# A change to a kernel

A Trainium2 kernel in Tile for eight cores. Each change is traced through the code before it is run; then its result is given, and at the end why.

## The inputs

From the reference program:

~~~python
kernel_name = 'mk_conv_preact_d2_conv_nchw192_122339'
~~~

The reference program's inputs, by name, type and shape, before any split over the cores:

~~~text
x: bfloat16 [2, 192, 64, 64]
L0_conv_w_qkv: bfloat16 [576, 192]
L0_conv_b_qkv: bfloat16 [576]
L0_conv_w_dw: bfloat16 [576, 1, 3, 3]
L0_conv_b_dw: bfloat16 [576]
L0_conv_w_proj: bfloat16 [192, 192]
L0_conv_b_proj: bfloat16 [192]
L0_conv_temperature: bfloat16 [4, 1, 1]
L1_conv_ln_w: bfloat16 [192]
L1_conv_ln_b: bfloat16 [192]
L1_conv_Wq: bfloat16 [192, 192]
L1_conv_Wk: bfloat16 [192, 192]
L1_conv_Wv: bfloat16 [192, 192]
L1_conv_w1: bfloat16 [1]
L1_conv_w2: bfloat16 [1]
~~~

## The kernel

This version passes the check below. Parts that the changes do not touch are left out, as marked.

~~~python
import numpy as np
import ml_dtypes
import concourse.bass as bass
import concourse.tile as tile
from concourse import mybir
F32 = mybir.dt.float32
BF = mybir.dt.bfloat16
AF = mybir.ActivationFunctionType
ALU = mybir.AluOpType
PSUM = bass.MemoryType.PSUM
ET = mybir.EngineType
C = 192
HD = 48
N = 4096
HC = 96
QC = 1024
EPS = 1e-5
def input_shard_spec():
    return {
        "x": ("core_a", None, None, None),
        "L0_conv_temperature": (("core_b", "hbm"), None, None),
    }
# ... lines 23 to 39 left out
def kernel(tc, ins, outs):
    nc = tc.nc
    V, A, T, G, S = nc.vector, nc.scalar, nc.tensor, nc.gpsimd, nc.sync
# ... lines 43 to 49 left out
    with (
        tc.tile_pool(name="sb", bufs=1) as sb,
# ... lines 52 to 54 left out
    ):
        psc = tc.tile_pool(name="ps", bufs=1, space=PSUM)
        ps = psc.__enter__()
        def mt(name):
            return ps.tile([128, 512], F32, tag="m", name=name, bufs=2)
        def at_(name):
            return ps.tile([128, 512], F32, tag="acc", name=name, bufs=2)
        def st(name):
            return ps.tile([128, 2, 512], F32, tag="S", name=name, bufs=2)
        def mm(out, lhsT, rhs, start=True, stop=True, **kw):
            T.matmul(out, lhsT, rhs, start=start, stop=stop, **kw)
        xs = sb.tile([HC, 2, N], BF, name="xs")
# ... lines 67 to 70 left out
        cb = sb.tile([128, 548], BF, name="cb")
        A.dma_start(out=cb[:], in_=cb_d[:])
        I128 = cb[:, 0:128]
        E64 = cb[:, 128:192]
        M2 = cb[0:112, 192:194]
        DUP = cb[0:48, 194:322]
        wq_sb = sb.tile([HD, 3, C], BF, name="wq_sb")
        for t in range(3):
            A.dma_start(out=wq_sb[:, t, :], in_=inp["L0_conv_w_qkv"][bass.ds(hidx * HD + t * C, HD), :])
        prm = sb.tile([HD, 27], BF, name="prm")
# ... lines 81 to 83 left out
        b24 = sb.tile([24, 128], BF, name="b24")
        G.memset(b24[:], 0.0)
        G.dma_start(out=b24[0:12, 0:48], in_=inp["L0_conv_b_qkv"].rearrange("(r p) -> r p", p=48))
        G.dma_start(out=b24[12:24, 0:48], in_=inp["L0_conv_b_dw"].rearrange("(r p) -> r p", p=48))
        tempb = sb.tile([128, 1], BF, name="tempb")
        A.dma_start(out=tempb[:], in_=inp["L0_conv_temperature"].rearrange("a b c -> (a b c)").partition_broadcast(128))
        wp_sb = sb.tile([HC, 2, C], BF, name="wp_sb")
        S.dma_start(out=wp_sb[:], in_=inp["L0_conv_w_proj"].rearrange("(a p) c -> p a c", a=2))
        bp_sb = sb.tile([HC, 2], BF, name="bp_sb")
        S.dma_start(out=bp_sb[:], in_=inp["L0_conv_b_proj"].rearrange("(a p) -> p a", a=2))
        bdv_sb = sb.tile([HD, 4], BF, name="bdv_sb")
        S.dma_start(out=bdv_sb[:], in_=inp["L0_conv_b_dw"][2 * C:3 * C].rearrange("(h p) -> p h", h=4))
        w1_sb = sb.tile([HC, 3, 2, C], BF, name="w1_sb")
        for i, nme in enumerate(("Wq", "Wk", "Wv")):
            S.dma_start(out=w1_sb[:, i], in_=inp["L1_conv_" + nme].rearrange("(a p) c -> p a c", a=2))
        lnb_row = sb.tile([HC, 2, C], BF, name="lnb_row")
        S.dma_start(out=lnb_row[:, 0, :], in_=inp["L1_conv_ln_w"].partition_broadcast(HC))
        S.dma_start(out=lnb_row[:, 1, :], in_=inp["L1_conv_ln_b"].partition_broadcast(HC))
        lnb_col = sb.tile([HC, 2], BF, name="lnb_col")
        S.dma_start(out=lnb_col[:], in_=inp["L1_conv_ln_b"].rearrange("(a p) -> p a", a=2))
        w12 = sb.tile([128, 2], BF, name="w12")
        S.dma_start(out=w12[:, 0:1], in_=inp["L1_conv_w1"].partition_broadcast(128))
        S.dma_start(out=w12[:, 1:2], in_=inp["L1_conv_w2"].partition_broadcast(128))
        l0c = tc.tile_pool(name="l0", bufs=1)
        l0 = l0c.__enter__()
        l0rc = tc.tile_pool(name="l0r", bufs=2)
        l0r = l0rc.__enter__()
        qkp = l0.tile([128, 66, 66], BF, name="qkp")
        vC = l0.tile([112, 66, 64], BF, name="vC")
        vA = l0.tile([112, 66, 64], BF, name="vA")
        vsb = l0.tile([128, 32, 64], BF, name="vsb")
        qd = l0.tile([128, 4, 2, 512], BF, name="qd")
        kh = l0.tile([128, 4, 512], BF, name="kh")
        warm = l0.tile([128, 512], BF, name="warm")
        V.memset(warm[:], 0.0)
        WTr = sb.tile([HC, 2, 256], BF, name="WTr")
        V.memset(WTr[:], 0.0)
        dgv = sb.tile([112, 6, HD], BF, name="dgv")
# ... lines 122 to 132 left out
        G.memset(vA[64:112, :, 63:64], 0.0)
        def warmup(k, name):
            p = st(name)
            for i in range(k):
                mm(p[:, i % 2, :], warm[:, 0:128], warm[:])
        st0 = sb.tile([HC, 12, 6], F32, name="st0")
        sA = sb.tile([HC, 2, 2], F32, name="sA")
        junk = l0.tile([HC, 1024], BF, name="junk")
        cf = sb.tile([128, 224], F32, name="cf")
        G.tensor_copy(cf[:], cb[:, 322:546])
        D2 = cf[:, 96:98]
        G6 = sb.tile([HC, 3, 96], F32, name="G6")
        for k, f in enumerate((1.0 / 6.0, 0.5 / 6.0, 1.0 / (6.0 * N))):
            G.tensor_scalar(G6[:, k, :], cf[0:96, 0:96], f, 1.0, ALU.mult, ALU.mult)
        cmask = sb.tile([128, 1], F32, name="cmask")
        G.tensor_copy(cmask[:], cb[:, 546:547])
        def bnA(q):
            V.bn_stats(st0[:, q, :], xs[:, 0, q * 512:(q + 1) * 512])
        def actA(q):
            sl = slice(q * 1024, (q + 1) * 1024)
            A.activation(junk[:], xs[:, 1, sl], AF.Identity, accum_out=sA[:, 0, q - 2:q - 1])
            A.activation(junk[:], xs[:, 1, sl], AF.Square, accum_out=sA[:, 1, q - 2:q - 1])
# ... lines 155 to 171 left out
        pp = mt("pprm")
        mm(pp[:, 0:27], DUP, prm[:])
        mm(pp[:, 32:56], b24[:], I128[0:24, 0:24])
        prmd = sb.tile([128, 33], F32, name="prmd")
# ... lines 176 to 180 left out
        dg = sb.tile([128, 9, 64], BF, name="dg")
# ... lines 182 to 189 left out
        absT = sb.tile([128, 1], F32, name="absT")
        tempf = sb.tile([128, 1], F32, name="tempf")
        V.tensor_copy(tempf[:], tempb[:])
        V.scalar_tensor_tensor(absT[:], tempf[:], -1.0, tempf[:], ALU.mult, ALU.max)
        biasq = sb.tile([128, 1], F32, name="biasq")
        biask = sb.tile([128, 1], F32, name="biask")
# ... lines 196 to 200 left out
        def group_fin(p, name):
            g = sb.tile([HC, 2, 2], F32, name=name + "_g")
            V.tensor_copy(g[:].rearrange("p a s -> p (a s)"), p[0:96, 0:4])
            var = sb.tile([HC, 2], F32, name=name + "_v")
            V.tensor_tensor(var[:], g[:, :, 0], g[:, :, 0], ALU.mult)
            V.tensor_tensor(var[:], g[:, :, 1], var[:], ALU.subtract)
            V.tensor_scalar(var[:], var[:], 0.0, EPS, ALU.max, ALU.add)
            A.activation(var[:], var[:], AF.Ln)
            r = sb.tile([HC, 2], F32, name=name + "_r")
            A.activation(r[:], var[:], AF.Exp, scale=-0.5)
            return g[:, :, 0], r
        mv = sb.tile([HC, 2, 2], F32, name="mv")
        mq = sb.tile([HC, 2], F32, name="mq")
# ... lines 214 to 217 left out
        pg = mt("pg0")
# ... lines 219 to 224 left out
        WTs = sb.tile([HC, 2, 256], BF, name="WTs")
        V.tensor_scalar(WTs[:, 0, :], WTr[:, 0, :], r0[:, 0:1], None, ALU.mult)
        A.activation(WTs[:, 1, :], WTr[:, 1, :], AF.Identity, scale=r0[:, 1:2])
        mhl = sb.tile([HC, 2, 2], BF, name="mhl")
# ... lines 229 to 233 left out
        biasqk = sb.tile([128, 1], F32, name="biasqk")
# ... lines 235 to 240 left out
        biasv = sb.tile([128, 1], F32, name="biasv")
        V.tensor_tensor(biasv[:], prmd[:, 29:30], pbv[:, 0:1], ALU.subtract)
        V.tensor_tensor(biasv[:], biasv[:], pbv[:, 1:2], ALU.subtract)
        def pre_qk(c, p=None):
            p = mt(f"pqk{c}")[:] if p is None else p
            for a in range(2):
                mm(p, WTs[:, a, 0:128], xs[:, a, c * 512:(c + 1) * 512], start=(a == 0), stop=(a == 1))
            V.tensor_scalar(qkp[:, 1 + 8 * c:9 + 8 * c, 1:65], p.rearrange("p (r w) -> p r w", r=8), biasqk[:], None, ALU.add)
        def pre_v(c, p=None):
            p = mt(f"pv{c}")[:] if p is None else p
            for a in range(2):
                mm(p, WTs[:, a, 128:256], xs[:, a, c * 512:(c + 1) * 512], start=(a == 0), stop=(a == 1))
            r0_, r1_ = 1 + 8 * c, 9 + 8 * c
            if c < 5:
                A.activation(vC[0:64, r0_:r1_, :], p[0:64, :].rearrange("p (r w) -> p r w", r=8), AF.Identity, bias=biasv[0:64])
            else:
                V.tensor_scalar(vC[0:64, r0_:r1_, :], p[0:64, :].rearrange("p (r w) -> p r w", r=8), biasv[0:64], None, ALU.add)
            G.tensor_copy(vC[64:112, r0_ - 1:r1_ - 1, :], vC[0:48, r0_:r1_, :])
            G.tensor_copy(vA[0:64, r0_:r1_, 1:64], vC[0:64, r0_:r1_, 0:63])
            G.tensor_copy(vA[64:112, r0_:r1_, 0:63], vC[0:48, r0_:r1_, 1:64])
        dws = {}
        def dw_taps(i, ks):
            if 0 in ks:
                dws[i] = (mt(f"dq{i}"), mt(f"dk{i}"))
            pq, pk = dws[i]
            for k in ks:
                dy, dx = k // 3, k % 3
                for c in range(2):
                    r = (2 * i + c) * 8 + dy
                    for (pp_, p0) in ((pq, 0), (pk, 64)):
                        mm(pp_[64 * c:64 * c + 64, :], dg[p0:p0 + 48, k, :], qkp[p0:p0 + 48, r:r + 8, dx:dx + 64],
                           start=(k == 0), stop=(k == 8))
        def dw_ev(i):
            pq, pk = dws.pop(i)
            qr = l0r.tile([128, 512], BF, name="qr")
            kr = l0r.tile([128, 512], BF, name="kr")
            if i == 0:
                A.activation(kr[:], pk[:], AF.Identity, bias=biask[:])
            V.tensor_scalar(qr[:], pq[:], biasq[:], None, ALU.add)
            if i > 0:
                V.tensor_scalar(kr[:], pk[:], biask[:], None, ALU.add)
            sq = l0r.tile([128, 2, 512], BF, name="sq")
            V.tensor_tensor(sq[:, 0, :], qr[:], qr[:], ALU.mult)
            V.tensor_tensor(sq[:, 1, :], kr[:], kr[:], ALU.mult)
            dws[i] = (qr, kr, sq)
        def dw_norm(i):
            qr, kr, sq = dws[i]
            pn = mt(f"pn{i}")
            for w in range(2):
                for t in range(4):
                    o = w * 8 + t * 2
                    mm(pn[:, o:o + 2], sq[0:112, w, t * 128:(t + 1) * 128], M2)
            rn = l0r.tile([128, 16], F32, name="rn")
            V.tensor_scalar(rn[:], pn[:, 0:16], 1e-24, None, ALU.max)
            dws[i] = (qr, kr, rn)
        def dw_rn(i):
            qr, kr, rn = dws[i]
            A.activation(rn[:], rn[:], AF.Ln, scale=float(2 ** 24))
            A.activation(rn[:], rn[:], AF.Exp, scale=-0.5)
            V.tensor_scalar(rn[:, 0:8], rn[:, 0:8], float(2 ** 12), None, ALU.mult)
            V.tensor_scalar(rn[:, 8:16], rn[:, 8:16], float(2 ** 12), tempf[:], ALU.mult, ALU.mult)
            R = l0r.tile([128, 16, 64], BF, name="R")
            V.tensor_copy(R[:, 8:16], rn[:, 8:16].unsqueeze(2).to_broadcast([128, 8, 64]))
            V.memset(R[:, 8:16, 48:49], 1.0)
            G.tensor_copy(R[:, 0:8], rn[:, 0:8].unsqueeze(2).to_broadcast([128, 8, 64]))
            G.memset(R[:, 0:8, 48:49], 1.0)
            dws[i] = (qr, kr, R)
        def dw_scale(i):
            qr, kr, R = dws.pop(i)
            for w, raw in ((1, kr), (0, qr)):
                pbc = mt(f"pbc{i}_{w}")
                for t in range(4):
                    o = w * 8 + t * 2
                    mm(pbc[:, t * 128:(t + 1) * 128], R[:, o:o + 2, :].rearrange("p a b -> p (a b)"), I128)
                if w == 0:
                    V.tensor_tensor(qd[:, i, 0, :], raw[:], pbc[:], ALU.mult)
                    V.tensor_copy(qd[0:64, i, 1, :], qd[64:128, i, 0, :])
                    V.tensor_copy(qd[64:128, i, 1, :], qd[0:64, i, 0, :])
                else:
                    V.tensor_tensor(kh[:, i, :], raw[:], pbc[:], ALU.mult)
        def dw_v(i, half):
            if half == 0:
                dws["v", i] = mt(f"dv{i}")
            pv = dws["v", i]
            for t in range(4 * half, 4 * half + 4):
                r = (8 * i + t) * 2
                for k, (src, dr) in enumerate(((vC, 0), (vC, 2), (vA, 0), (vA, 1), (vA, 2))):
                    mm(pv[:, t * 48:(t + 1) * 48], src[:, r + dr:r + dr + 2, :], dgv[:, k, :], start=(k == 0), stop=(k == 4))
            if half == 1:
                dws.pop(("v", i))
                V.tensor_copy(vsb[:, 8 * i:8 * i + 8, 0:48], pv[:, 0:384].rearrange("p (t c) -> p t c", t=8))
        acc_of, s_of, e_of = {}, {}, {}
        def avlag(n):
            vi = SEQ[n][0]
            m = n - VFIRST[vi]
            if vi == 0:
                return 2
            return {0: 5, 1: 4, 2: 4, 3: 3, 4: 3}.get(m, 2)
        def emitS(n):
            vi, g, i, t, par = SEQ[n]
            s = st(f"s{n}")
            s_of[n] = s
            for c in range(2):
                for r in range(2):
                    mm(s[64 * c:64 * c + 64, r, :],
                       kh[64 * r:64 * r + 49, i, t * 128 + 64 * c:t * 128 + 64 * c + 64],
                       qd[64 * r:64 * r + 49, g, par, :])
        def emitE(n):
            s = s_of.pop(n)
            e = l0r.tile([128, 1024], BF, name="e", bufs=7)
            e_of[n] = e
            sf = s[:].rearrange("p a b -> p (a b)")
            A.activation(e[:], sf, AF.Exp)
# ... lines 354 to 366 left out
        WpT = sb.tile([128, 4, C], BF, name="WpT")
        bpp = sb.tile([HC, 2], F32, name="bpp")
        Xcm = sb.tile([97, 2, N], BF, name="Xcm")
        xsq = sb.tile([HC, 2, N], BF, name="xsq")
        Xtm = sb.tile([128, 32, 194], BF, name="Xtm")
        G.memset(Xtm[:, :, 96:97], 1.0)
        G.memset(Xtm[:, :, 193:194], 1.0)
        gram = sb.tile([HC, 2, 97], F32, name="gram")
        def prep_proj(a):
            for hh in range(2):
                p = mt(f"wpt{a}{hh}")
                for h2 in range(2):
                    h = hh * 2 + h2
                    for r in (0, 64):
                        mm(p[r:r + 48, h2 * 96:h2 * 96 + 96], wp_sb[:, a, h * 48:(h + 1) * 48], I128[0:96, 0:96])
                for r in (0, 64):
                    V.tensor_copy(WpT[r:r + 48, 2 * hh:2 * hh + 2, a * HC:(a + 1) * HC], p[r:r + 48, 0:192].rearrange("p (h c) -> p h c", h=2))
        def prep_projb():
            p = mt("pbp")
            for a in range(2):
                for h in range(4):
                    mm(p[0:96, a:a + 1], WpT[0:48, h, a * HC:(a + 1) * HC], bdv_sb[:, h:h + 1], start=(h == 0), stop=(h == 3))
            V.tensor_tensor(bpp[:], p[0:96, 0:2], bp_sb[:], ALU.add)
        fin = {}
        s2g = [l0.tile([128, 512], F32, name=f"s2_{g}") for g in range(4)]
        seen = set()
        def fin_acc(vi):
            g = VIS[vi][0]
            acc = acc_of.pop(vi)
            if g in seen:
                V.tensor_tensor(s2g[g][:], s2g[g][:], acc[0][:], ALU.add)
            else:
                V.tensor_copy(s2g[g][:], acc[0][:])
            seen.add(g)
            V.tensor_tensor(s2g[g][:], s2g[g][:], acc[1][:], ALU.add)
        def fin_den(g):
            s2 = s2g[g]
            pd = mt(f"pd{g}")
            for t in range(4):
                mm(pd[:, 2 * t:2 * t + 2], s2[:, t * 128:(t + 1) * 128], D2)
            rd = l0r.tile([128, 8], F32, name="rd")
            V.reciprocal(rd[:], pd[:, 0:8])
            Rd = l0r.tile([128, 8, 64], BF, name="Rd")
            V.tensor_copy(Rd[:], rd[:].unsqueeze(2).to_broadcast([128, 8, 64]))
            fin[g] = Rd
        def fin_send(g):
            s2, Rd = s2g[g], fin[g]
            pr_ = mt(f"prd{g}")
            for t in range(4):
                mm(pr_[:, t * 128:(t + 1) * 128], Rd[:, 2 * t:2 * t + 2, :].rearrange("p a b -> p (a b)"), I128)
            at = l0r.tile([128, 512], BF, name="at")
            V.tensor_tensor(at[:], s2[:], pr_[:], ALU.mult)
            ag = l0r.tile([128, 8, 512], BF, name="ag")
            with tc.collective(replica_groups=[list(range(8))], shared_outs=[ag[:]], sems=1) as cc:
                (recv,) = cc.sems
                inc = cc.remote_dma_broadcast_einops(ag[:], at[:], remote_sem=recv, repeat="R p f -> S p R f")
                cc.wait_inc(recv, inc, acquire=[ag[:]])
            fin[g] = ag
        def fin_my(g):
            ag = fin[g]
            my = l0r.tile([128, 4, 512], BF, name="my")
            if g < 3:
                G.tensor_copy(my[:], ag[:, bass.ds(bidx * 4, 4), :])
            else:
                V.tensor_copy(my[:, 0:1], ag[:, bass.ds(bidx * 4, 1), :])
                A.copy(my[:, 3:4], ag[:, bass.ds(bidx * 4 + 3, 1), :])
                V.tensor_copy(my[:, 1:3], ag[:, bass.ds(bidx * 4 + 1, 2), :])
            fin[g] = my
        def fin_proj(g, a):
            my = fin[g]
            mk = at_ if g == 3 and a == 1 else mt
            p = [mk(f"pp{g}{a}{c}")[:] for c in range(2)]
            for h in range(4):
                for c in range(2):
                    mm(p[c][0:96, :], WpT[64 * c:64 * c + 48, h, a * HC:(a + 1) * HC],
                       my[64 * c:64 * c + 48, h, :],
                       start=(h == 0), stop=(h == 3 and not (g == 3 and c == 1)))
            for c in range(2):
                ch = 2 * g + c
                sl = slice(ch * 512, (ch + 1) * 512)
                if g == 3 and c == 1:
                    mm(p[c][0:96, :], I128[0:96, 0:96], xs[:, a, sl], start=False, stop=True)
                    A.activation(Xcm[0:96, a, sl], p[c][0:96, :], AF.Identity, bias=bpp[:, a:a + 1])
                    A.activation(xsq[:, a, sl], Xcm[0:96, a, sl], AF.Square)
                else:
                    V.scalar_tensor_tensor(Xcm[0:96, a, sl], p[c][0:96, :], bpp[:, a:a + 1], xs[:, a, sl], ALU.add, ALU.add)
                    G.tensor_tensor(xsq[:, a, sl], Xcm[0:96, a, sl], Xcm[0:96, a, sl], ALU.mult)
        def fin_tr(g, k):
            p = mt(f"px{g}{k}")
            j0 = g * 8 + 2 * k
            for t in range(2):
                j = j0 + t
                for a in range(2):
                    mm(p[:, t * 192 + a * 96:t * 192 + a * 96 + 96], Xcm[0:96, a, j * 128:(j + 1) * 128], I128[0:96, 0:96])
            o = Xtm[:, j0:j0 + 2, :].rearrange("p t (a c) -> p (t a) c", a=2)[:, :, 0:96]
            i_ = p[:, 0:384].rearrange("p (ta c) -> p ta c", ta=4)
            if g == 3 and k % 2 == 1:
                A.copy(o, i_)
            else:
                V.tensor_copy(o, i_)
        def fin_gram(g):
            p = mt(f"gr{g}")
            for j in range(g * 8, g * 8 + 8):
                mm(p[0:96, 0:97], Xtm[:, j, 0:96], Xtm[:, j, 0:97], start=(j == g * 8), stop=False, skip_group_check=True)
                mm(p[0:96, 97:194], Xtm[:, j, 97:193], Xtm[:, j, 97:194], start=False, stop=(j == g * 8 + 7), skip_group_check=True)
            pv_ = p[0:96, 0:194].rearrange("p (a c) -> p a c", a=2)
            if g == 3:
                gram_sums(pv_, e1s)
            elif g == 0:
                V.tensor_copy(gram[:], pv_)
            else:
                V.tensor_tensor(gram[:], gram[:], pv_, ALU.add)
        e1p = sb.tile([HC, 2, 2], F32, name="e1p")
        e1s = sb.tile([HC, 2, 2], F32, name="e1s")
        def gram_sums(src, dst):
            gtmp = sb.tile([HC, 2, 96], F32, name="gtmp" + ("p" if dst is e1p else "s"))
            V.tensor_tensor(gtmp[:], src[:, :, 0:96], I128[0:96, 0:96].unsqueeze(1).to_broadcast([96, 2, 96]), ALU.mult)
            V.tensor_copy(dst[:, :, 0:1], src[:, :, 96:97])
            V.reduce_sum(dst[:, :, 1], gtmp[:], axis=mybir.AxisListType.X)
        def stat_prev():
            gram_sums(gram[:], e1p)
        Wc = sb.tile([HC, 3, 2, C], BF, name="Wc")
        M1T = sb.tile([HC, 2, 2, 97], BF, name="M1T")
        M1Z = sb.tile([HC, 2, C], BF, name="M1Z")
        WvT = sb.tile([HC, 2, C], BF, name="WvT")
        qb = sb.tile([HC, 2, 2], F32, name="qb")
        qbb = sb.tile([HC, 2, 2], BF, name="qbb")
        czq = sb.tile([97, 2], F32, name="czq")
        czb = sb.tile([HC, 2], BF, name="czb")
        WvTh = sb.tile([97, 2, C], BF, name="WvTh")
        ab = sb.tile([128, 2], F32, name="ab")
        tmpw = sb.tile([HC, 2, C], F32, name="tmpw")
        def prep_ab():
            e12 = sb.tile([128, 2], F32, name="e12")
            mx = sb.tile([128, 1], F32, name="mx")
            V.tensor_tensor(mx[:], w12[:, 0:1], w12[:, 1:2], ALU.max)
            V.tensor_scalar(e12[:], w12[:], mx[:], None, ALU.subtract)
            A.activation(e12[:], e12[:], AF.Exp)
            V.tensor_tensor(mx[:], e12[:, 0:1], e12[:, 1:2], ALU.add)
            V.reciprocal(mx[:], mx[:])
            V.tensor_scalar(ab[:], e12[:], mx[:], None, ALU.mult)
        sm = sb.tile([HC, 2], F32, name="sm")
        def prep_w(i):
            V.tensor_tensor(tmpw[:], w1_sb[:, i], lnb_row[:, 0:1, :].to_broadcast([HC, 2, C]), ALU.mult)
            V.reduce_sum(sm[:], tmpw[:], axis=mybir.AxisListType.X)
            V.tensor_scalar(sm[:], sm[:], 1.0 / C, None, ALU.mult)
            V.tensor_tensor(Wc[:, i], tmpw[:], sm[:].unsqueeze(2).to_broadcast([HC, 2, C]), ALU.subtract)
            if i < 2:
                V.tensor_tensor(tmpw[:], w1_sb[:, i], lnb_row[:, 1:2, :].to_broadcast([HC, 2, C]), ALU.mult)
                V.reduce_sum(qb[:, i, :], tmpw[:], axis=mybir.AxisListType.X)
                V.tensor_copy(qbb[:, i, :], qb[:, i, :])
        def prep_m():
            for (dst, l, r_) in (("T", 0, 1), ("Z", 1, 0)):
                p = mt("pm" + dst)
                for cc_ in range(2):
                    for d in range(2):
                        mm(p[0:96, cc_ * 192:(cc_ + 1) * 192], Wc[:, l, d, cc_ * HC:(cc_ + 1) * HC], Wc[:, r_, d, :], start=(d == 0), stop=(d == 1))
                if dst == "T":
                    V.tensor_copy(M1T[:].rearrange("p a b c -> p (a b) c")[:, :, 0:96], p[0:96, 0:384].rearrange("p (k c) -> p k c", k=4))
                else:
                    V.tensor_copy(M1Z[:].rearrange("p a c -> p (a c)"), p[0:96, 0:384])
# ... lines 528 to 542 left out
        def prep_v():
# ... lines 544 to 548 left out
            wvT = sb.tile([HC, 2, C], BF, name="wvT")
# ... lines 550 to 568 left out
        dw_v(0, 1)
        pre_qk(4, at_("pqa4")[:])
        pre_v(4, at_("pva4")[:])
        dw_scale(0)
        prep_ab()
        VIS = [(0, (0, 1)), (1, (0, 1)), (0, (2,)), (1, (2,)), (2, (0, 1, 2)), (0, (3,)), (1, (3,)), (2, (3,)), (3, (0, 1, 2, 3))]
        SEQ, VFIRST, VLAST = [], {}, {}
        for vi, (g, bl) in enumerate(VIS):
# ... lines 577 to 582 left out
        bg = {}
        def at_step(n, *fs):
            bg.setdefault(n, []).extend(fs)
        at_step(0, lambda: dw_taps(1, range(0, 4)))
        at_step(1, lambda: dw_taps(1, range(4, 9)), lambda: dw_ev(1))
        at_step(3, lambda: dw_v(1, 0))
        at_step(4, lambda: dw_norm(1), lambda: dw_v(1, 1))
        at_step(5, lambda: dw_rn(1), lambda: dw_scale(1))
        for (b, i) in ((8, 2), (32, 3)):
            at_step(b + 0, lambda i=i: pre_qk(2 * i + 1))
            at_step(b + 1, lambda i=i: pre_v(2 * i + 1))
            if i < 3:
                at_step(b + 2, lambda i=i: pre_qk(2 * i + 2))
                at_step(b + 3, lambda i=i: pre_v(2 * i + 2))
            o = b + 5
            for q in range(3):
                at_step(o + q, lambda i=i, q=q: dw_taps(i, range(3 * q, 3 * q + 3)))
            at_step(o + 2, lambda i=i: dw_ev(i))
            at_step(o + 6, lambda i=i: dw_norm(i))
            at_step(o + 7, lambda i=i: dw_v(i, 0))
            at_step(o + 8, lambda i=i: dw_rn(i), lambda i=i: dw_v(i, 1))
            at_step(o + 11, lambda i=i: dw_scale(i))
        at_step(48, lambda: G.memset(Xcm[96:97, 0, :], 1.0), lambda: prep_proj(0))
        at_step(50, lambda: prep_proj(1))
        at_step(52, prep_projb)
        for vi in range(8):
            at_step(VLAST[vi] + 2, lambda vi=vi: fin_acc(vi))
        for g, vi in ((0, 5), (1, 6), (2, 7)):
            b = VLAST[vi] + 1
            at_step(b + 4, lambda g=g: fin_den(g))
            at_step(b + 6, lambda g=g: fin_send(g))
            at_step(b + 12, lambda g=g: fin_my(g))
            at_step(b + 15, lambda g=g: fin_proj(g, 0))
            at_step(b + 17, lambda g=g: fin_proj(g, 1))
            for k in range(4):
                at_step(b + 19 + k, lambda g=g, k=k: fin_tr(g, k))
            at_step(b + 25, lambda g=g: fin_gram(g))
        at_step(126, lambda: stat_prev())
        for k, f in zip((50, 52, 54, 57, 59, 61), (lambda: prep_w(0), lambda: prep_w(1), lambda: prep_w(2), prep_m, prep_s, prep_v)):
            at_step(k, f)
        NS = 128
# ... lines 624 to 643 left out
        fin_my(3)
        fin_proj(3, 0)
        fin_proj(3, 1)
        for k in range(4):
            fin_tr(3, k)
        fin_gram(3)
        l0rc.__exit__(None, None, None)
        l0c.__exit__(None, None, None)
        psc.__exit__(None, None, None)
        l1c = tc.tile_pool(name="l1", bufs=1)
        l1 = l1c.__enter__()
        l1rc = tc.tile_pool(name="l1r", bufs=2)
        l1r = l1rc.__enter__()
        psc = tc.tile_pool(name="ps1", bufs=1, space=PSUM)
        ps1 = psc.__enter__()
        def tt_(name):
            return ps1.tile([128, 512], F32, tag="t", name=name, bufs=4)
        def ut_(name):
            return ps1.tile([128, 512], F32, tag="u", name=name, bufs=4)
        pg = tt_("pg1")
        mm(pg[0:96, 0:4], G6[:, 2, :], e1p[:].rearrange("p a s -> p (a s)"), start=True, stop=False)
        mm(pg[0:96, 0:4], G6[:, 2, :], e1s[:].rearrange("p a s -> p (a s)"), start=False, stop=True)
        m1, r1 = group_fin(pg, "g1")
        rm = sb.tile([HC, 2], F32, name="rm")
        V.tensor_tensor(rm[:], r1[:], m1, ALU.mult)
        Xg = l1.tile([HC, 2, QC], BF, name="Xg")
        def make_xg(n):
            for a in range(2):
                V.tensor_scalar(Xg[:, a, n * 512:(n + 1) * 512], Xcm[0:96, a, bass.ds(hidx * QC + n * 512, 512)],
                                r1[:, a:a + 1], rm[:, a:a + 1], ALU.mult, ALU.subtract)
        wst = sb.tile([HC, 2, 2], BF, name="wst")
        wsq = sb.tile([HC, 2, 2], BF, name="wsq")
        r2 = sb.tile([HC, 3, 2], F32, name="r2")
        cst = sb.tile([HC, 2, 2], F32, name="cst")
        rmh = sb.tile([HC, 2, 2], BF, name="rmh")
        onesf = sb.tile([HC, 128], F32, name="onesf")
# ... lines 680 to 694 left out
        cbc = sb.tile([128, 2], F32, name="cbc")
        A.copy(cbc[:], pc[:, 0:2])
        def tok_mm(p, k, sl):
            for a in range(2):
                mm(p[:, 2 * k:2 * k + 2], Xcm[0:96, a, sl], wst[:, a, :], start=(a == 0), stop=False)
            for a in range(2):
                mm(p[:, 2 * k:2 * k + 2], xsq[:, a, sl], wsq[:, a, :], start=False, stop=(a == 1))
        def tok_var(p, k, name):
            mu = sb.tile([128, k], F32, name=name + "_mu")
            e2 = sb.tile([128, k], F32, name=name + "_e2")
            pv_ = p[:, 0:2 * k].rearrange("p (j s) -> p j s", s=2)
            V.tensor_scalar(mu[:], pv_[:, :, 0], cbc[:, 0:1], None, ALU.add)
            V.tensor_scalar(e2[:], pv_[:, :, 1], cbc[:, 1:2], None, ALU.add)
            V.tensor_tensor(mu[:], mu[:], mu[:], ALU.mult)
            V.tensor_tensor(e2[:], e2[:], mu[:], ALU.subtract)
            V.tensor_scalar(e2[:], e2[:], 0.0, EPS, ALU.max, ALU.add)
            A.activation(e2[:], e2[:], AF.Ln)
            return e2
        Qa = l1.tile([97, 2, QC], BF, name="Qa")
        zst = {}
        def own_stats(n):
            p = tt_(f"pown{n}")
            for t in range(4):
                tok_mm(p, t, bass.ds(hidx * QC + n * 512 + t * 128, 128))
            lnq = tok_var(p, 4, f"own{n}")
            rq = sb.tile([128, 4], F32, name=f"rq{n}")
            A.activation(rq[:], lnq[:], AF.Exp, scale=-0.5)
            Rq = l1r.tile([128, 4, 97], BF, name="Rq")
            V.tensor_copy(Rq[:], rq[:].unsqueeze(2).to_broadcast([128, 4, 97]))
            zst[n] = Rq
        def zmm(n, jc):
            p = ut_(f"pq{n}{jc}") if n == 0 else tt_(f"pq{n}{jc}")
            for a in range(2):
                mm(p[0:97, :], M1T[:, a, jc, :], Xg[:, a, n * 512:(n + 1) * 512], start=(a == 0), stop=(a == 1))
            return p
        def rbc_of(n):
            Rq = zst.pop(n)
            p = tt_(f"pbq{n}")
            for t in range(4):
                mm(p[0:97, t * 128:(t + 1) * 128], Rq[:, t, :], I128)
            rbc = l1r.tile([97, 512], F32, name="rbc")
            A.copy(rbc[:], p[0:97, :])
            return rbc
        def qa_fin(n, jc, p, rbc):
            qt_ = l1r.tile([97, 512], F32, name="qt_")
            V.tensor_tensor(qt_[:], p[0:97, :], rbc[:], ALU.mult)
            A.activation(Qa[:, jc, n * 512:(n + 1) * 512], qt_[:], AF.Identity, scale=rcol[:, jc:jc + 1], bias=czr[:, jc:jc + 1])
        own_stats(0)
        pwz = ut_("pwz")
        for cc_ in range(2):
            k = 0
            for z in range(2):
                for hl in range(2):
                    mm(pwz[0:96, cc_:cc_ + 1], M1Z[:, z, cc_ * HC:(cc_ + 1) * HC], rmh[:, z, hl:hl + 1], start=(k == 0), stop=(k == 3))
                    k += 1
        A.copy(M1T[:, :, 0, 96], pwz[0:96, 0:2])
        k = 0
        for z in range(2):
            for hl in range(2):
                mm(pwz[96:97, 8:9], rmh[:, z, hl:hl + 1], czb[:, z:z + 1], start=(k == 0), stop=(k == 3), tile_position=(0, 96), skip_group_check=True)
                k += 1
        A.copy(czq[96:97, 0:1], pwz[96:97, 8:9])
        zp = [None, zmm(0, 1)]
        zp[0] = zmm(0, 0)
        rcol = sb.tile([97, 2], F32, name="rcol")
        G.memset(rcol[:], 1.0)
        G.tensor_copy(rcol[0:96, :], r1[:])
        czr = sb.tile([97, 2], F32, name="czr")
        G.tensor_tensor(czr[:], czq[:], rcol[:], ALU.mult)
        rstd = sb.tile([128, 32], F32, name="rstd")
        rstd15 = sb.tile([128, 32], F32, name="rstd15")
        nlr = sb.tile([128, 32], F32, name="nlr")
        stdb = sb.tile([128, 32], BF, name="stdb")
        def key_mm(j0, j1):
            p = tt_(f"ptk{j0}")
            for j in range(j0, j1):
                tok_mm(p, j - j0, slice(j * 128, (j + 1) * 128))
            return p
        def key_stats(p, j0, j1):
            lv = tok_var(p, j1 - j0, f"key{j0}")
            A.activation(stdb[:, j0:j1], lv[:], AF.Exp, scale=0.5)
            A.activation(rstd[:, j0:j1], lv[:], AF.Exp, scale=-0.5)
            A.activation(rstd15[:, j0:j1], lv[:], AF.Exp, scale=-0.75)
            V.tensor_scalar(nlr[:, j0:j1], lv[:], -0.5, None, ALU.mult)
            V.tensor_copy(Xtm[:, j0:j1, 193], stdb[:, j0:j1])
        pk0 = key_mm(0, 8)
        rbc = rbc_of(0)
        key_stats(pk0, 0, 8)
        qa_fin(0, 1, zp[1], rbc)
        pk1 = key_mm(8, 32)
        for hf in range(2):
            p = ut_(f"pst{hf}")
            for t in range(4):
                mm(p[96:97, t * 128:(t + 1) * 128], stdb[:, hf * 4 + t:hf * 4 + t + 1], I128, tile_position=(0, 96))
            (V.tensor_copy if hf == 0 else A.copy)(Xcm[96:97, 1, hf * 512:(hf + 1) * 512], p[96:97, :])
        qa_fin(0, 0, zp[0], rbc)
        key_stats(pk1, 8, 32)
        pt = ut_("pstd")
        mm(pt[0:24, 0:128], stdb[:, 8:32], I128)
        stdT = sb.tile([24, 128], BF, name="stdT")
        V.tensor_copy(stdT[:], pt[0:24, 0:128])
        S.dma_start(out=Xcm[96:97, 1, 1024:4096].rearrange("o (j t) -> o j t", j=24), in_=stdT[:])
        r1p = sb.tile([HC, 2], F32, name="r1p")
        base = l1.tile([HC, 2, QC], F32, name="base")
        def late_a():
            make_xg(1)
            own_stats(1)
        def late_b():
            rbc = rbc_of(1)
            for jc in range(2):
                qa_fin(1, jc, zmm(1, jc), rbc)
        def late_c():
            for a in range(2):
                V.tensor_scalar(WvTh[0:96, a, :], WvT[:, a, :], r1[:, a:a + 1], None, ALU.mult)
            pr = tt_("pr")
            k = 0
            for a in range(2):
                for hl in range(2):
                    mm(pr[96:97, 0:192], rmh[:, a, hl:hl + 1], WvT[:, a, :], start=(k == 0), stop=(k == 3), tile_position=(0, 96))
                    k += 1
            V.tensor_copy(WvTh[96:97, 0, :], pr[96:97, 0:192])
        def late_d():
            V.tensor_scalar(r1p[:], r1[:], 1.0, None, ALU.add)
            for a in range(2):
                V.tensor_scalar(base[:, a, :], Xcm[0:96, a, bass.ds(hidx * QC, QC)], r1p[:, a:a + 1], rm[:, a:a + 1], ALU.mult, ALU.subtract)
        s1, e1, racc = {}, {}, {}
        CH = [(0, 512), (512, 384), (896, 128)]
        STEPS = [(n, jj) for n in range(len(CH)) for jj in range(16)]
        def S1(k):
            n, jj = STEPS[k]
            q0, w = CH[n]
            s1[k] = []
            for b in range(2):
                j = jj * 2 + b
                s = tt_(f"t{n}_{j}")
                for a in range(2):
                    mm(s[:, 0:w], Xcm[0:97, a, j * 128:(j + 1) * 128], Qa[:, a, q0:q0 + w], start=(a == 0), stop=(a == 1))
                s1[k].append(s)
        def E1(k):
# ... lines 834 to 836 left out
            e = l1r.tile([128, 2, 512], BF, name="e1", bufs=3)
            rr = l1r.tile([128, 2, 512], BF, name="rr", bufs=3)
            r2t = l1r.tile([128, 2, 512], BF, name="r2t", bufs=3)
            def ex(b):
                j = jj * 2 + b
                A.activation(e[:, b, 0:w], s[b][:, 0:w], AF.Exp, bias=nlr[:, j:j + 1], scale=rstd[:, j:j + 1])
            def re(b):
                j = jj * 2 + b
                V.tensor_scalar(rr[:, b, 0:w], s[b][:, 0:w], rstd15[:, j:j + 1], 0.0, ALU.mult, ALU.max)
# ... lines 846 to 866 left out
        def U1(n):
            q0, w = CH[n]
            acc = racc.pop(n)
            U = l1r.tile([128, 4, 194], BF, name="U")
            cn = l1r.tile([128, 4], F32, name="cn")
            tmp = l1r.tile([128, 4, 194], F32, name="utmp")
            for qt in range(w // 128):
                A.activation(tmp[:, qt, :], acc[qt][:, 194:388], AF.Identity, scale=ab[:, 1:2])
                V.reciprocal(cn[:, qt:qt + 1], acc[qt][:, 193:194])
                V.tensor_scalar(cn[:, qt:qt + 1], cn[:, qt:qt + 1], ab[:, 0:1], None, ALU.mult)
                V.scalar_tensor_tensor(U[:, qt, :], acc[qt][:, 0:194], cn[:, qt:qt + 1], tmp[:, qt, :], ALU.mult, ALU.add)
            outq[n] = U
        def O1(n):
            q0, w = CH[n]
            last = n == len(CH) - 1
            U = outq.pop(n)
            UT = l1r.tile([97, 2, 512], BF, name="UT")
# ... lines 884 to 888 left out
            ot = l1r.tile([HC, 2, w], BF, name=f"ot{n}", bufs=1)
# ... lines 890 to 894 left out
            og = l1r.tile([HC, 8, 2 * w], BF, name=f"og{n}", bufs=1)
# ... lines 896 to 900 left out
            for b in range(2):
                for a in range(2):
                    eng = A if last and a == 1 else S
                    eng.dma_start(out=ov[b, a, :, :, q0:q0 + w], in_=og[:, 4 * b:4 * b + 4, a * w:(a + 1) * w])
        late = {4: late_a, 7: late_b, 9: late_c, 11: late_d}
# ... lines 906 to 926 left out
~~~

## The check

Each version is built for the chip and then run in the instruction-level simulator with its race detector on. The run must end, and the outputs must be finite and agree with the reference within bounds. A version can fail by a data race, a semaphore race, a deadlock, NaN or inf, wrong values, a read of memory that it has not written, or a refusal by the build. The simulator fills memory that was never written with NaN and refuses most reads of bytes that still belong to an earlier tile. Tile gives a tile its slot at its first write; tiles of one tag take their slots in the order in which the code first writes them, while other ready work may be reordered; a deadlock over slots is found when the kernel is built.

## Change 1, to the kernel above

~~~diff
--- before.py
+++ after.py
@@ -140,9 +140,9 @@
         junk = l0.tile([HC, 1024], BF, name="junk")
         cf = sb.tile([128, 224], F32, name="cf")
         G.tensor_copy(cf[:], cb[:, 322:546])
-        D2 = cf[:, 96:98]
-        G6 = sb.tile([HC, 3, 96], F32, name="G6")
-        for k, f in enumerate((1.0 / 6.0, 0.5 / 6.0, 1.0 / (6.0 * N))):
+        D2 = cb[:, 418:420]
+        G6 = sb.tile([HC, 4, 96], F32, name="G6")
+        for k, f in enumerate((1.0 / 6.0, 0.5 / 6.0, 1.0 / (6.0 * N), 512.0 / (6.0 * N))):
             G.tensor_scalar(G6[:, k, :], cf[0:96, 0:96], f, 1.0, ALU.mult, ALU.mult)
         cmask = sb.tile([128, 1], F32, name="cmask")
         G.tensor_copy(cmask[:], cb[:, 546:547])
@@ -259,9 +259,9 @@
             G.tensor_copy(vA[0:64, r0_:r1_, 1:64], vC[0:64, r0_:r1_, 0:63])
             G.tensor_copy(vA[64:112, r0_:r1_, 0:63], vC[0:48, r0_:r1_, 1:64])
         dws = {}
-        def dw_taps(i, ks):
+        def dw_taps(i, ks, mk=mt):
             if 0 in ks:
-                dws[i] = (mt(f"dq{i}"), mt(f"dk{i}"))
+                dws[i] = (mk(f"dq{i}"), mk(f"dk{i}"))
             pq, pk = dws[i]
             for k in ks:
                 dy, dx = k // 3, k % 3
@@ -305,9 +305,10 @@
             G.tensor_copy(R[:, 0:8], rn[:, 0:8].unsqueeze(2).to_broadcast([128, 8, 64]))
             G.memset(R[:, 0:8, 48:49], 1.0)
             dws[i] = (qr, kr, R)
-        def dw_scale(i):
-            qr, kr, R = dws.pop(i)
-            for w, raw in ((1, kr), (0, qr)):
+        def dw_scale(i, ws=(1, 0)):
+            qr, kr, R = dws[i]
+            for w in ws:
+                raw = (qr, kr)[w]
                 pbc = mt(f"pbc{i}_{w}")
                 for t in range(4):
                     o = w * 8 + t * 2
@@ -389,6 +390,7 @@
             V.tensor_tensor(bpp[:], p[0:96, 0:2], bp_sb[:], ALU.add)
         fin = {}
         s2g = [l0.tile([128, 512], F32, name=f"s2_{g}") for g in range(4)]
+        s2b = [l0.tile([128, 512], BF, name=f"s2b_{g}") for g in range(4)]
         seen = set()
         def fin_acc(vi):
             g = VIS[vi][0]
@@ -398,19 +400,18 @@
             else:
                 V.tensor_copy(s2g[g][:], acc[0][:])
             seen.add(g)
-            V.tensor_tensor(s2g[g][:], s2g[g][:], acc[1][:], ALU.add)
+            V.tensor_tensor(s2b[g][:] if vi >= 5 else s2g[g][:], s2g[g][:], acc[1][:], ALU.add)
         def fin_den(g):
-            s2 = s2g[g]
             pd = mt(f"pd{g}")
             for t in range(4):
-                mm(pd[:, 2 * t:2 * t + 2], s2[:, t * 128:(t + 1) * 128], D2)
+                mm(pd[:, 2 * t:2 * t + 2], s2b[g][:, t * 128:(t + 1) * 128], D2)
             rd = l0r.tile([128, 8], F32, name="rd")
             V.reciprocal(rd[:], pd[:, 0:8])
             Rd = l0r.tile([128, 8, 64], BF, name="Rd")
             V.tensor_copy(Rd[:], rd[:].unsqueeze(2).to_broadcast([128, 8, 64]))
             fin[g] = Rd
         def fin_send(g):
-            s2, Rd = s2g[g], fin[g]
+            s2, Rd = s2b[g], fin[g]
             pr_ = mt(f"prd{g}")
             for t in range(4):
                 mm(pr_[:, t * 128:(t + 1) * 128], Rd[:, 2 * t:2 * t + 2, :].rearrange("p a b -> p (a b)"), I128)
@@ -432,25 +433,33 @@
                 A.copy(my[:, 3:4], ag[:, bass.ds(bidx * 4 + 3, 1), :])
                 V.tensor_copy(my[:, 1:3], ag[:, bass.ds(bidx * 4 + 1, 2), :])
             fin[g] = my
-        def fin_proj(g, a):
+        stL = sb.tile([HC, 2, 6], F32, name="stL")
+        sL = sb.tile([HC, 2, 2], F32, name="sL")
+        def fin_proj(g, a, hs=(0, 1, 2, 3)):
             my = fin[g]
-            mk = at_ if g == 3 and a == 1 else mt
-            p = [mk(f"pp{g}{a}{c}")[:] for c in range(2)]
-            for h in range(4):
+            if 0 in hs:
+                mk = at_ if g == 3 and a == 1 else mt
+                fin[g, a] = [mk(f"pp{g}{a}{c}")[:] for c in range(2)]
+            p = fin[g, a]
+            for h in hs:
                 for c in range(2):
                     mm(p[c][0:96, :], WpT[64 * c:64 * c + 48, h, a * HC:(a + 1) * HC],
                        my[64 * c:64 * c + 48, h, :],
                        start=(h == 0), stop=(h == 3 and not (g == 3 and c == 1)))
+            if 3 not in hs:
+                return
             for c in range(2):
                 ch = 2 * g + c
                 sl = slice(ch * 512, (ch + 1) * 512)
                 if g == 3 and c == 1:
                     mm(p[c][0:96, :], I128[0:96, 0:96], xs[:, a, sl], start=False, stop=True)
-                    A.activation(Xcm[0:96, a, sl], p[c][0:96, :], AF.Identity, bias=bpp[:, a:a + 1])
-                    A.activation(xsq[:, a, sl], Xcm[0:96, a, sl], AF.Square)
+                    A.activation(Xcm[0:96, a, sl], p[c][0:96, :], AF.Identity, bias=bpp[:, a:a + 1], accum_out=sL[:, a, 0:1])
+                    A.activation(xsq[:, a, sl], Xcm[0:96, a, sl], AF.Square, accum_out=sL[:, a, 1:2])
                 else:
                     V.scalar_tensor_tensor(Xcm[0:96, a, sl], p[c][0:96, :], bpp[:, a:a + 1], xs[:, a, sl], ALU.add, ALU.add)
                     G.tensor_tensor(xsq[:, a, sl], Xcm[0:96, a, sl], Xcm[0:96, a, sl], ALU.mult)
+                    if g == 3:
+                        V.bn_stats(stL[:, a, :], Xcm[0:96, a, sl])
         def fin_tr(g, k):
             p = mt(f"px{g}{k}")
             j0 = g * 8 + 2 * k
@@ -460,24 +469,26 @@
                     mm(p[:, t * 192 + a * 96:t * 192 + a * 96 + 96], Xcm[0:96, a, j * 128:(j + 1) * 128], I128[0:96, 0:96])
             o = Xtm[:, j0:j0 + 2, :].rearrange("p t (a c) -> p (t a) c", a=2)[:, :, 0:96]
             i_ = p[:, 0:384].rearrange("p (ta c) -> p ta c", ta=4)
-            if g == 3 and k % 2 == 1:
+            if g == 3:
                 A.copy(o, i_)
             else:
                 V.tensor_copy(o, i_)
-        def fin_gram(g):
-            p = mt(f"gr{g}")
-            for j in range(g * 8, g * 8 + 8):
+        def fin_gram(g, half):
+            if half == 0:
+                fin["gr", g] = mt(f"gr{g}")
+            p = fin["gr", g]
+            for k in range(4):
+                j = g * 8 + half * 4 + k
                 mm(p[0:96, 0:97], Xtm[:, j, 0:96], Xtm[:, j, 0:97], start=(j == g * 8), stop=False, skip_group_check=True)
                 mm(p[0:96, 97:194], Xtm[:, j, 97:193], Xtm[:, j, 97:194], start=False, stop=(j == g * 8 + 7), skip_group_check=True)
+            if half == 0:
+                return
             pv_ = p[0:96, 0:194].rearrange("p (a c) -> p a c", a=2)
-            if g == 3:
-                gram_sums(pv_, e1s)
-            elif g == 0:
+            if g == 0:
                 V.tensor_copy(gram[:], pv_)
             else:
                 V.tensor_tensor(gram[:], gram[:], pv_, ALU.add)
         e1p = sb.tile([HC, 2, 2], F32, name="e1p")
-        e1s = sb.tile([HC, 2, 2], F32, name="e1s")
         def gram_sums(src, dst):
             gtmp = sb.tile([HC, 2, 96], F32, name="gtmp" + ("p" if dst is e1p else "s"))
             V.tensor_tensor(gtmp[:], src[:, :, 0:96], I128[0:96, 0:96].unsqueeze(1).to_broadcast([96, 2, 96]), ALU.mult)
@@ -569,7 +580,9 @@
         dw_v(0, 1)
         pre_qk(4, at_("pqa4")[:])
         pre_v(4, at_("pva4")[:])
+        dw_taps(1, range(9), at_)
         dw_scale(0)
+        dw_ev(1)
         prep_ab()
         VIS = [(0, (0, 1)), (1, (0, 1)), (0, (2,)), (1, (2,)), (2, (0, 1, 2)), (0, (3,)), (1, (3,)), (2, (3,)), (3, (0, 1, 2, 3))]
         SEQ, VFIRST, VLAST = [], {}, {}
@@ -583,11 +596,11 @@
         bg = {}
         def at_step(n, *fs):
             bg.setdefault(n, []).extend(fs)
-        at_step(0, lambda: dw_taps(1, range(0, 4)))
-        at_step(1, lambda: dw_taps(1, range(4, 9)), lambda: dw_ev(1))
-        at_step(3, lambda: dw_v(1, 0))
-        at_step(4, lambda: dw_norm(1), lambda: dw_v(1, 1))
-        at_step(5, lambda: dw_rn(1), lambda: dw_scale(1))
+        at_step(1, lambda: dw_v(1, 0))
+        at_step(2, lambda: dw_norm(1))
+        at_step(3, lambda: dw_v(1, 1))
+        at_step(4, lambda: dw_rn(1), lambda: dw_scale(1, (1,)))
+        at_step(5, lambda: dw_scale(1, (0,)))
         for (b, i) in ((8, 2), (32, 3)):
             at_step(b + 0, lambda i=i: pre_qk(2 * i + 1))
             at_step(b + 1, lambda i=i: pre_v(2 * i + 1))
@@ -595,13 +608,15 @@
                 at_step(b + 2, lambda i=i: pre_qk(2 * i + 2))
                 at_step(b + 3, lambda i=i: pre_v(2 * i + 2))
             o = b + 5
-            for q in range(3):
-                at_step(o + q, lambda i=i, q=q: dw_taps(i, range(3 * q, 3 * q + 3)))
-            at_step(o + 2, lambda i=i: dw_ev(i))
-            at_step(o + 6, lambda i=i: dw_norm(i))
-            at_step(o + 7, lambda i=i: dw_v(i, 0))
-            at_step(o + 8, lambda i=i: dw_rn(i), lambda i=i: dw_v(i, 1))
-            at_step(o + 11, lambda i=i: dw_scale(i))
+            for q in range(5):
+                at_step(o + q, lambda i=i, q=q: dw_taps(i, range(2 * q, min(9, 2 * q + 2))))
+            at_step(o + 4, lambda i=i: dw_ev(i))
+            at_step(o + 8, lambda i=i: dw_norm(i))
+            at_step(o + 9, lambda i=i: dw_v(i, 0))
+            at_step(o + 10, lambda i=i: dw_rn(i))
+            at_step(o + 11, lambda i=i: dw_v(i, 1))
+            at_step(o + 13, lambda i=i: dw_scale(i, (1,)))
+            at_step(o + 14, lambda i=i: dw_scale(i, (0,)))
         at_step(48, lambda: G.memset(Xcm[96:97, 0, :], 1.0), lambda: prep_proj(0))
         at_step(50, lambda: prep_proj(1))
         at_step(52, prep_projb)
@@ -612,11 +627,13 @@
             at_step(b + 4, lambda g=g: fin_den(g))
             at_step(b + 6, lambda g=g: fin_send(g))
             at_step(b + 12, lambda g=g: fin_my(g))
-            at_step(b + 15, lambda g=g: fin_proj(g, 0))
-            at_step(b + 17, lambda g=g: fin_proj(g, 1))
+            for a in range(2):
+                for hh in range(2):
+                    at_step(b + 15 + 2 * a + hh, lambda g=g, a=a, hh=hh: fin_proj(g, a, (2 * hh, 2 * hh + 1)))
             for k in range(4):
-                at_step(b + 19 + k, lambda g=g, k=k: fin_tr(g, k))
-            at_step(b + 25, lambda g=g: fin_gram(g))
+                at_step(b + 20 + k, lambda g=g, k=k: fin_tr(g, k))
+            for k in range(2):
+                at_step(b + 25 + k, lambda g=g, k=k: fin_gram(g, k))
         at_step(126, lambda: stat_prev())
         for k, f in zip((50, 52, 54, 57, 59, 61), (lambda: prep_w(0), lambda: prep_w(1), lambda: prep_w(2), prep_m, prep_s, prep_v)):
             at_step(k, f)
@@ -644,9 +661,20 @@
         fin_my(3)
         fin_proj(3, 0)
         fin_proj(3, 1)
+        mvL = sb.tile([HC, 2, 2], F32, name="mvL")
+        mqL = sb.tile([HC, 2], F32, name="mqL")
+        for a in range(2):
+            V.bn_aggr(mvL[:, a, :], stL[:, a, :])
+        V.tensor_tensor(mqL[:], mvL[:, :, 0], mvL[:, :, 0], ALU.mult)
+        V.tensor_tensor(mvL[:, :, 1], mqL[:], mvL[:, :, 1], ALU.add)
+        pgL = mt("pgL")
+        mm(pgL[0:96, 0:4], G6[:, 2, :], e1p[:].rearrange("p a s -> p (a s)"), start=True, stop=False)
+        mm(pgL[0:96, 0:4], G6[:, 3, :], mvL[:].rearrange("p a s -> p (a s)"), start=False, stop=False)
+        mm(pgL[0:96, 0:4], G6[:, 2, :], sL[:].rearrange("p a s -> p (a s)"), start=False, stop=True)
+        m1, r1 = group_fin(pgL, "g1")
         for k in range(4):
             fin_tr(3, k)
-        fin_gram(3)
+        warmup(8, "wc")
         l0rc.__exit__(None, None, None)
         l0c.__exit__(None, None, None)
         psc.__exit__(None, None, None)
@@ -660,10 +688,6 @@
             return ps1.tile([128, 512], F32, tag="t", name=name, bufs=4)
         def ut_(name):
             return ps1.tile([128, 512], F32, tag="u", name=name, bufs=4)
-        pg = tt_("pg1")
-        mm(pg[0:96, 0:4], G6[:, 2, :], e1p[:].rearrange("p a s -> p (a s)"), start=True, stop=False)
-        mm(pg[0:96, 0:4], G6[:, 2, :], e1s[:].rearrange("p a s -> p (a s)"), start=False, stop=True)
-        m1, r1 = group_fin(pg, "g1")
         rm = sb.tile([HC, 2], F32, name="rm")
         V.tensor_tensor(rm[:], r1[:], m1, ALU.mult)
         Xg = l1.tile([HC, 2, QC], BF, name="Xg")
@@ -739,28 +763,6 @@
             qt_ = l1r.tile([97, 512], F32, name="qt_")
             V.tensor_tensor(qt_[:], p[0:97, :], rbc[:], ALU.mult)
             A.activation(Qa[:, jc, n * 512:(n + 1) * 512], qt_[:], AF.Identity, scale=rcol[:, jc:jc + 1], bias=czr[:, jc:jc + 1])
-        own_stats(0)
-        pwz = ut_("pwz")
-        for cc_ in range(2):
-            k = 0
-            for z in range(2):
-                for hl in range(2):
-                    mm(pwz[0:96, cc_:cc_ + 1], M1Z[:, z, cc_ * HC:(cc_ + 1) * HC], rmh[:, z, hl:hl + 1], start=(k == 0), stop=(k == 3))
-                    k += 1
-        A.copy(M1T[:, :, 0, 96], pwz[0:96, 0:2])
-        k = 0
-        for z in range(2):
-            for hl in range(2):
-                mm(pwz[96:97, 8:9], rmh[:, z, hl:hl + 1], czb[:, z:z + 1], start=(k == 0), stop=(k == 3), tile_position=(0, 96), skip_group_check=True)
-                k += 1
-        A.copy(czq[96:97, 0:1], pwz[96:97, 8:9])
-        zp = [None, zmm(0, 1)]
-        zp[0] = zmm(0, 0)
-        rcol = sb.tile([97, 2], F32, name="rcol")
-        G.memset(rcol[:], 1.0)
-        G.tensor_copy(rcol[0:96, :], r1[:])
-        czr = sb.tile([97, 2], F32, name="czr")
-        G.tensor_tensor(czr[:], czq[:], rcol[:], ALU.mult)
         rstd = sb.tile([128, 32], F32, name="rstd")
         rstd15 = sb.tile([128, 32], F32, name="rstd15")
         nlr = sb.tile([128, 32], F32, name="nlr")
@@ -777,23 +779,46 @@
             A.activation(rstd15[:, j0:j1], lv[:], AF.Exp, scale=-0.75)
             V.tensor_scalar(nlr[:, j0:j1], lv[:], -0.5, None, ALU.mult)
             V.tensor_copy(Xtm[:, j0:j1, 193], stdb[:, j0:j1])
+        pwz = ut_("pwz")
+        for cc_ in range(2):
+            k = 0
+            for z in range(2):
+                for hl in range(2):
+                    mm(pwz[0:96, cc_:cc_ + 1], M1Z[:, z, cc_ * HC:(cc_ + 1) * HC], rmh[:, z, hl:hl + 1], start=(k == 0), stop=(k == 3))
+                    k += 1
+        k = 0
+        for z in range(2):
+            for hl in range(2):
+                mm(pwz[96:97, 8:9], rmh[:, z, hl:hl + 1], czb[:, z:z + 1], start=(k == 0), stop=(k == 3), tile_position=(0, 96), skip_group_check=True)
+                k += 1
+        A.copy(M1T[:, :, 0, 96], pwz[0:96, 0:2])
+        A.copy(czq[96:97, 0:1], pwz[96:97, 8:9])
+        own_stats(0)
         pk0 = key_mm(0, 8)
+        zp = [None, zmm(0, 1)]
+        zp[0] = zmm(0, 0)
+        rcol = sb.tile([97, 2], F32, name="rcol")
+        G.memset(rcol[:], 1.0)
+        G.tensor_copy(rcol[0:96, :], r1[:])
+        czr = sb.tile([97, 2], F32, name="czr")
+        G.tensor_tensor(czr[:], czq[:], rcol[:], ALU.mult)
         rbc = rbc_of(0)
         key_stats(pk0, 0, 8)
         qa_fin(0, 1, zp[1], rbc)
-        pk1 = key_mm(8, 32)
         for hf in range(2):
             p = ut_(f"pst{hf}")
             for t in range(4):
                 mm(p[96:97, t * 128:(t + 1) * 128], stdb[:, hf * 4 + t:hf * 4 + t + 1], I128, tile_position=(0, 96))
             (V.tensor_copy if hf == 0 else A.copy)(Xcm[96:97, 1, hf * 512:(hf + 1) * 512], p[96:97, :])
         qa_fin(0, 0, zp[0], rbc)
-        key_stats(pk1, 8, 32)
-        pt = ut_("pstd")
-        mm(pt[0:24, 0:128], stdb[:, 8:32], I128)
-        stdT = sb.tile([24, 128], BF, name="stdT")
-        V.tensor_copy(stdT[:], pt[0:24, 0:128])
-        S.dma_start(out=Xcm[96:97, 1, 1024:4096].rearrange("o (j t) -> o j t", j=24), in_=stdT[:])
+        def late_k():
+            pk1 = key_mm(8, 32)
+            key_stats(pk1, 8, 32)
+            pt = tt_("pstd")
+            mm(pt[0:24, 0:128], stdb[:, 8:32], I128)
+            stdT = sb.tile([24, 128], BF, name="stdT")
+            V.tensor_copy(stdT[:], pt[0:24, 0:128])
+            S.dma_start(out=Xcm[96:97, 1, 1024:4096].rearrange("o (j t) -> o j t", j=24), in_=stdT[:])
         r1p = sb.tile([HC, 2], F32, name="r1p")
         base = l1.tile([HC, 2, QC], F32, name="base")
         def late_a():
@@ -902,7 +927,7 @@
                 for a in range(2):
                     eng = A if last and a == 1 else S
                     eng.dma_start(out=ov[b, a, :, :, q0:q0 + w], in_=og[:, 4 * b:4 * b + 4, a * w:(a + 1) * w])
-        late = {4: late_a, 7: late_b, 9: late_c, 11: late_d}
+        late = {0: late_k, 4: late_a, 7: late_b, 9: late_c, 11: late_d}
         S1(0)
         for k in range(len(STEPS)):
             n, jj = STEPS[k]
~~~

### Trace

1. Hunks in order:
- D2 becomes `cb[:, 418:420]` (bf16); G6 gains row 3, 512/(6N).
- `dw_taps` takes `mk`; `dw_scale` takes `ws` and no longer pops.
- `s2b`, four bf16 [128, 512] tiles in l0; `fin_acc` with vi >= 5 writes them; `fin_den` and `fin_send` read them.
- `stL`, `sL`; `fin_proj` splits by `hs`, with PSUM tiles kept in `fin[g, a]`; accum_out and bn_stats for g=3.
- `fin_tr(3, k)` evacuates on ScalarE; `fin_gram` splits in halves with one "m" tile held between; e1s goes.
- `dw_taps(1)` moves to tag "acc", before the loop, with `dw_ev(1)`; step numbers shift.
- mvL, mqL, pgL and `group_fin` now stand before `fin_tr(3)`; `warmup(8, "wc")` replaces `fin_gram(3)`.
- L1 start reordered; `late_k` holds key chunk 8..32, pstd moves from "u" to "t".

2. D2: cf copies cb columns 322..545, so cf 96:98 is cb 418:420. The matmul now has bf16 on both sides, so no dtype mix. G6 has four rows and enumerate gives four factors.

3. Who writes s2b? Counting 8 steps per block, VIS holds 16 blocks, giving NS = 128. vi 5, 6, 7 are the last visits of g = 0, 1, 2; vi 4 is g=2's first and stays in s2g. For vi=5, acc[0] is added into s2g[0], then `s2b = s2g + acc[1]`, one PSUM input, the limit that the Trainium skill sets for VectorE. vi=8 (g=3) copies acc[0] to s2g and writes s2b[3]. Its call lies in the left-out lines, presumably `fin_acc(8)`. The bf16 rounding hits numerator and denominator at about 2^-9, beside a result that was already sent as bf16.

4. Space. l0: 8712 + 8448 + 8448 + 4096 + 8192 + 4096 + 1024 + 2048 + 8192 + 4096 = 57352 bytes. l0r, mostly e 14336, ag 16384, my 8192, is about 55.5 KB. The printed sb tiles come near 88 KB (xs, Xcm, xsq 49152; Xtm 12416). About 201 KB against about 212,800 bytes: some 10 KB spare, hidden small tiles aside.

5. `dw_taps(1, range(9), at_)`: the last tap reads rows (2+1)*8+2 = 26 to 33. `pre_qk(4)` writes rows 33..40 and stands above it. dq1 and dk1 take the acc slots after pqa4 and pva4 are read, and `dw_ev(1)` frees them before AV accumulators are first written in code order. `dw_ev(1)` replaces dws[1] with (qr, kr, sq); dw_norm(1) at 2, dw_rn at 4, then `dw_scale(1, (1,))` and `(0,)` read the same (qr, kr, R). Leaving dws[i] unpopped costs only a Python reference.

6. Deadlines. kh block 1 is written at step 4, needed at n=8; vsb block 1 at 3. For i=2, o=13: taps 13..17, dw_ev 17, norm 21, scale 26 and 27, needed at n=32 (kh) and n=48 (qd). For i=3, o=37: scale 50 and 51, needed at 72 and later. The tap ranges are 0-1, 2-3, 4-5, 6-7, 8, and dw_ev is listed after the last. No late read.

7. "m" slots (two) held across steps. dw_taps i=3 holds both over 37..41; no other m tile falls there. dv3 is held 46..48, and at 48 dw_v(3, 1) is listed before prep_proj(0). At 50 and 51 each pbc is read in its own step.

8. The fin phase. With b = 80, 88, 96: g0 proj 95..98, tr 100..103, gram 105, 106; g1 proj 103..106, tr 108..111, gram 113, 114; g2 proj 111..114, tr 116..119, gram 121, 122. At 103, fin_tr(0, 3) is listed before fin_proj(1, 0), fine. At 105 `fin_gram(0, 0)` holds gr0, then fin_proj(1, 1, (0, 1)) first writes pp110 and pp111: three live tiles on two slots. Is this a deadlock? pp111 waits for gr0 or pp110.

9. gr0 is freed by its second half, at 106 in the code, and the gram evacuation. Those matmuls need Xtm columns from fin_tr(0, *) at 100..103 and the first half of gr0; none needs pp111. They first write no new tile of tag m, so the first-write order does not hold them back. Other ready work may be reordered past a write blocked on a slot, so gr0's second half goes ahead, VectorE reads gr0, and pp111 gets its slot. The dependency graph has no cycle. At 113 gr1, pp210, pp211 repeat it. This is a stall, and a build failure only if the scheduler kept TensorE strictly in code order.

10. Do interleaved groups disturb each other? gr0, pp110 and pp111 are in different banks; within gr0 only j = g*8 starts, and the second region follows with start=False, cleared by that first start. `fin_gram(g, 1)` stops at j = g*8+7.

11. stat_prev at 126 follows gram 2 at 122, so e1p holds sums over g = 0..2. For ch=6, bn_aggr gives mean and variance; mqL adds mean², times 512/(6N). For ch=7, sL holds sum and sum of squares, times 1/(6N). Together 4096 tokens, as before. sL[:, a, 0:1] and 1:2 are written for both a before pgL reads; the accumulator form is the one actA uses. mvL and stL are fully written. pgL is fp32 by fp32, three matmuls into one [96, 4] group, start on the first only.

12. warmup writes an S tile from warm (memset) and nothing reads it. Removing fin_gram(3) removes only e1s, whose printed reader is gone too. Xtm for g=3 is still written, by ScalarE.

13. L1: pwz's groups write partitions 0..95 and 96: different quadrants, and the second start spares the first data. Both copies follow; M1T column 96 is written before zmm(0, 0), czq[96] before czr. Tag u: pwz, pq01, pq00, pst0 fill four, pst1 reuses pwz's slot.

14. late_k at 0. Xcm[96, 1, 1024:] is first read by S1(4) (j=8), and rstd, nlr and Xtm column 193 for j >= 8 from step 4 on. S1(0) needs only columns 0..255, from pst0. The loop body is left out, but late[0] precedes S1(4) unless S1 runs four steps ahead, more than the four t slots at two per step support. ptk8 waits for s tiles that E1(0) frees, which needs nothing of ptk8; pstd is in t, so AV accumulators in u cannot block it.

15. Weighing: no certain fault. The riskiest new access is pp111 at step 105 with gr0 and pp110 live; it is closed by gr0's second half depending only on Xtm and gr0. The next risk is late_k's row DMA against S1(4), closed by `late = {0: late_k, ...}`. The forecast is a pass, with a build-time slot deadlock the main alternative.

Verdict before the run: it passes the check (chance of passing: 80 in 100).

### Result

The version deadlocked.

~~~text
concourse.bass_interp.DeadlockException: Deadlock detected!
Tile pp111_2355 (needed by I-2357, InstMatmult from kernel.py::65) is waiting for a slot of tag 'm' of pool 'ps' (bufs=2); all of that tag's slots are held by gr0_2345, pp110_2354.
If the tiles on a line above must be live at the same time, raise bufs= for their tag or give some of them another tag.
Core 0, ins I-2358, InstMatmult from kernel.py::65 deadlocked waiting for instruction I-2357, InstMatmult from kernel.py::65 to start in instruction I-2358
Core 0, ins I-2359, InstMatmult from kernel.py::65 deadlocked waiting for instruction I-2357, InstMatmult from kernel.py::65 to start in instruction I-2359
Core 0, ins I-2364, InstMatmult from kernel.py::65 deadlocked waiting for instruction I-2363, InstMatmult from concourse/kernels/
~~~

## Trying a fix

Step 8 found this; step 9 wrongly excused it. At 105 gr0_2345 and pp110_2354 hold both 'm' slots; pp111_2355 at I-2357 waits, blocking the later matmuls that free either. Step 113 repeats it. Shifting gram to b + 27 and 28 separates the lifetimes; the cut I-2363 line adds nothing.

~~~diff
--- before.py
+++ after.py
@@ -634,5 +634,5 @@
                 at_step(b + 20 + k, lambda g=g, k=k: fin_tr(g, k))
             for k in range(2):
-                at_step(b + 25 + k, lambda g=g, k=k: fin_gram(g, k))
+                at_step(b + 27 + k, lambda g=g, k=k: fin_gram(g, k))
         at_step(126, lambda: stat_prev())
         for k, f in zip((50, 52, 54, 57, 59, 61), (lambda: prep_w(0), lambda: prep_w(1), lambda: prep_w(2), prep_m, prep_s, prep_v)):
~~~

Gram halves now run at 107/108, 115/116 and 123/124, after each projection pair is evacuated. At 108 and 116 the gram half is registered before the next transpose, so one slot suffices. Gram 2 ends before stat_prev at 126. No tile or byte is added. The remaining risk is a second fault in the reordered L1 start or late_k, whose loop is not printed; a pass is likely. Chance of passing: 85 in 100.

The patched version passed the check.

The run confirms that moving the gram halves closes the reported deadlock and that nothing else fails the check; the patched version was not run on a chip. The patch cures the fault and keeps both splits. It gives up two steps of slack before `stat_prev`. The absolute steps rest on the left-out filling of `VLAST`. Raising `bufs` was closed: the tags m, acc and S already fill all eight PSUM banks.

## Why change 1 failed

A tile's slot is taken at its first write and returns only after its last use. When the releasing matmuls stand on the same engine behind the write that waits for the slot, and that engine's order is fixed, as `tc.manual_schedule` fixes TensorE's here, the wait never ends; the message shows later TensorE work waiting behind the blocked matmul. Before the change, `fin_gram` filled and evacuated its tile in one call, so none stayed live when the projection pair was opened.

On a chip. The build stops while the instructions are being ordered, so no program exists and nothing reaches a chip.

The trace in hindsight. Step 8 found the exact three tiles. Step 9 then closed them wrongly: "gr0's second half goes ahead, VectorE reads gr0, and pp111 gets its slot." Leave to reorder ready work does not hold for TensorE here: `tc.manual_schedule` keeps its matmuls in the order written, so none is carried past one blocked on a slot. Step 9 itself named the condition under which the build fails, without testing it, and step 15 repeated the error. Step 10 is also false where it puts gr0, pp110 and pp111 in different banks: tag m has two slots of one bank each, so pp111 can only take the bank of one of the other two after that tile is released.

Step 14's remark that ptk8 waits for tiles that E1(0) frees is a different case: the printed readers in E1 are on ScalarE and VectorE, not TensorE matmuls behind the blocked one, and where E1(0) stands relative to late_k is in the left-out lines. The patched version keeps `late = {0: late_k, ...}` and passed, so no fault showed there. The collision that step 9 expected at 113 follows from the same spacing of the steps, but the build stopped before it could be seen.

To carry over. When the use of a tile, such as a PSUM accumulation, is split over schedule steps, count the live tiles of its tag from its first write to its last use. If the count exceeds `bufs`, and the instructions that lead to a release are written after the blocked one on the same engine, whose order is fixed (as by `tc.manual_schedule`), expect a slot deadlock and do not rely on reordering to avoid it.
